# A change to a kernel

A Trainium2 kernel in Tile for eight cores. Each change is traced through the code before it is run; then its result is given, and at the end why.

## The inputs

From the reference program:

~~~python
kernel_name = 'mk_flamingo_gated_d1_seqx_r8_84c938'
~~~

The reference program's inputs, by name, type and shape, before any split over the cores:

~~~text
x: bfloat16 [32, 128, 128]
ctx_1024: bfloat16 [32, 128, 128]
g_xattn: bfloat16 [1]
g_ffn: bfloat16 [1]
L0_xattn_W_qkv: bfloat16 [128, 384]
L0_xattn_b_qkv: bfloat16 [384]
L0_xattn_W_out: bfloat16 [128, 128]
L0_xattn_b_out: bfloat16 [128]
L0_ffn_Wg: bfloat16 [128, 8]
L0_ffn_W1: bfloat16 [8, 128, 512]
L0_ffn_b1: bfloat16 [8, 512]
L0_ffn_W2: bfloat16 [8, 512, 128]
L0_ffn_b2: bfloat16 [8, 128]
~~~

## The kernel

This version passes the check below.

~~~python
import ml_dtypes
import numpy as np
import concourse.bass as bass
from concourse import mybir
from concourse.kernels.custom_comms.operand import get_peer_info
from concourse.libnrt import ArmIdentity
ALL = ("core_a", "core_b", "hbm")
F32, BF16, U32, I16, I32 = mybir.dt.float32, mybir.dt.bfloat16, mybir.dt.uint32, mybir.dt.int16, mybir.dt.int32
AF, OP, AX = mybir.ActivationFunctionType, mybir.AluOpType, mybir.AxisListType
NB = 4
H, HD = 16, 8
E, FF, CAP = 8, 512, 512
C = 128
C2 = 32
TINY, HUGE = 1e-25, 1e25
EPS = 1e-5
SCALE = HD ** -0.5
def input_shard_spec():
    return {"x": (ALL, None, None), "ctx_1024": (ALL, None, None)}
def host_consts():
    e = np.arange(8)
    bf = np.zeros((128, 132), np.float32)
    bf[:, :128] = np.eye(128)
    bf[np.arange(128), 128 + (np.arange(128) // 8) % 4] = 1.0
    tri = np.zeros((128, 392), np.float32)
    tok = np.array([2 * (p % 64) + p // 64 for p in range(128)])
    tri[:, 0:128] = E * (tok[:, None] < tok[None, :])
    tri[:, 128:256] = E
    tri[:, 256:384] = np.eye(128) - 1.0 / 128
    tri[0, 384:392] = e
    f = np.zeros((128, 18), np.float32)
    f[:, 0:8] = e
    f[:, 8:16] = np.arange(128)[:, None] * E + e
    for i in range(2):
        f[:, 16 + i] = (C + np.arange(128) % C2) * E + 4 * i + np.arange(128) // C2
    slots = (np.arange(C)[None, :] * E + e[:, None]).reshape(1, -1)
    return bf, tri, f, slots
def kernel(tc, ins, outs):
    nc = tc.nc
    out = outs[0]
    phys = {ArmIdentity(k, n=128).logical: ArmIdentity(k, n=128).pa for k in range(128)}
    bfc, tric, fc, slotc = host_consts()
    b16 = ml_dtypes.bfloat16
    c_bf = nc.inline_tensor(bfc.astype(b16))
    c_tri = nc.inline_tensor(tric.astype(b16))
    c_f = nc.inline_tensor(fc)
    c_idf = nc.inline_tensor(np.eye(128, dtype=np.float32))
    c_io = nc.inline_tensor(slotc.astype(np.int16))
    c_lt = nc.inline_tensor(np.tril(np.ones((8, 8), np.float32), -1))
    ET = mybir.EngineType
    with tc.sbuf_pool(name="sb", bufs=1) as sb, tc.sbuf_pool(name="wk", bufs=3) as wk, \
         tc.psum_pool(name="psO", bufs=1) as psO, tc.psum_pool(name="psM", bufs=2) as psM, tc.psum_pool(name="psA", bufs=4) as psA, \
         tc.manual_schedule(engines={ET.PE, ET.Activation, ET.DVE, ET.Pool}):
        T = lambda shape, dt, nm: sb.tile(shape, dt, name=nm)
        pm = lambda shape, dt: psM.tile(shape, dt, name="pm")
        po = lambda shape, dt: psO.tile(shape, dt, name="o")
        pl = lambda shape, dt: psO.tile(shape, dt, name="l")
        def mm(o, lhsT, rhs, start=True, stop=True):
            nc.tensor.matmul(o, lhsT=lhsT, rhs=rhs, start=start, stop=stop)
        ctx, x = T([128, NB, 128], BF16, "ctx"), T([128, NB, 136], BF16, "x")
        cb, tri = T([128, 132], BF16, "cb"), T([128, 392], BF16, "tri")
        wqkv, cf = T([128, 384], BF16, "wqkv"), T([128, 18], F32, "cf")
        bqkv, bout, brow = T([128, 3], BF16, "bqkv"), T([128, 1], BF16, "bout"), T([1, 128], BF16, "brow")
        g2, wout, wg = T([128, 2], BF16, "g2"), T([128, 128], BF16, "wout"), T([128, E], BF16, "wg")
        bb, crow = T([128, 128], BF16, "bb"), T([128, 136], BF16, "crow")
        idf, io = T([128, 128], F32, "idf"), T([128, E * C], I16, "io")
        lt = T([128, 8], F32, "lt")
        w1 = [T([128, 4, FF], BF16, f"w1_{i}") for i in range(2)]
        w2 = [T([128, 4, 4, 128], BF16, f"w2_{i}") for i in range(2)]
        epst, onet, wm = T([128, 1], F32, "epst"), T([128, 1], F32, "onet"), T([128, 512], BF16, "wm")
        va = T([128, NB, H, HD + 1], BF16, "va")
        nc.vector.memset(wm[:], 0.0)
        nc.vector.memset(epst[:], EPS)
        nc.vector.memset(onet[:], 1.0)
        nc.vector.memset(x[:, :, 128:136], 0.0)
        nc.vector.memset(crow[:], 0.0)
        nc.vector.memset(bb[:], 0.0)
        nc.vector.memset(va[:, :, :, HD:HD + 1], 1.0)
        xv = ins["x"].rearrange("b (m i) d -> i m b d", i=2)
        for i in range(2):
            nc.sync.dma_start(out=x[64 * i:64 * i + 64, :, 0:128], in_=xv[i])
        nc.gpsimd.dma_start(out=cb[:], in_=c_bf[:, :])
        nc.sync.dma_start(out=ctx[:], in_=ins["ctx_1024"].rearrange("b n d -> n b d"))
        nc.scalar.preload_act_table_set("natural_log_exp_and_others")
        nc.gpsimd.dma_start(out=g2[:, 0:1], in_=ins["g_xattn"].rearrange("(o g) -> o g", o=1).to_broadcast([128, 1]))
        nc.gpsimd.dma_start(out=brow[:], in_=ins["L0_xattn_b_out"].rearrange("(o p) -> o p", o=1))
        nc.sync.dma_start(out=wqkv[:], in_=ins["L0_xattn_W_qkv"][:, :])
        nc.gpsimd.dma_start(out=g2[:, 1:2], in_=ins["g_ffn"].rearrange("(o g) -> o g", o=1).to_broadcast([128, 1]))
        nc.sync.dma_start(out=bqkv[:], in_=ins["L0_xattn_b_qkv"].rearrange("(t p) -> p t", p=128))
        nc.sync.dma_start(out=wout[:], in_=ins["L0_xattn_W_out"][:, :])
        nc.sync.dma_start(out=tri[:], in_=c_tri[:, :])
        nc.sync.dma_start(out=wg[:], in_=ins["L0_ffn_Wg"][:, :])
        nc.sync.dma_start(out=bout[:], in_=ins["L0_xattn_b_out"].rearrange("(p o) -> p o", o=1))
        nc.sync.dma_start(out=cf[:], in_=c_f[:, :])
        nc.sync.dma_start(out=io[:], in_=c_io[:, :].to_broadcast([128, E * C]))
        nc.sync.dma_start(out=idf[:], in_=c_idf[:, :])
        nc.sync.dma_start(out=bb[0:32], in_=ins["L0_ffn_b1"].rearrange("e (j p) -> (e j) p", p=128))
        nc.sync.dma_start(out=bb[32:40], in_=ins["L0_ffn_b2"][:, :])
        for i in range(2):
            nc.sync.dma_start(out=w1[i][:], in_=ins["L0_ffn_W1"][4 * i:4 * i + 4].rearrange("e p f -> p e f"))
            nc.sync.dma_start(out=w2[i][:], in_=ins["L0_ffn_W2"][4 * i:4 * i + 4].rearrange("e (j p) h -> p e j h", p=128))
        pid = nc.sync.partition_id()
        nc.sync.dma_start(out=lt[:], in_=c_lt[bass.ds(pid, 1), :].to_broadcast([128, 8]))
        ident, cmask = cb[:, 0:128], cb[:, 128:132]
        ustrict, ones8, center = tri[:, 0:128], tri[:, 128:256], tri[:, 256:384]
        off_row = tri[:, 384:392]
        row = lambda k: ident[:, k:k + 1].to_broadcast([128, 128])
        iota8, pe8, pe2 = cf[:, 0:8], cf[:, 8:16], cf[:, 16:18]
        mv, rs = T([128, NB, 2], F32, "mv"), T([128, NB], F32, "rs")
        mv2, rs2 = T([128, NB, 2], F32, "mv2"), T([128, NB], F32, "rs2")
        xh, qT, qx = T([128, NB, 128], BF16, "xh"), T([128, NB, 128], BF16, "qT"), T([128, NB, 4, 128], BF16, "qx")
        bqkv_f, cmf, bqm = T([128, 3], F32, "bqkv_f"), T([128, 4], F32, "cmf"), T([128, 4], F32, "bqm")
        kT, ctxT = T([128, NB * 128], BF16, "kT"), T([128, NB * 128], BF16, "ctxT")
        xT = T([128, NB + 1, 128], BF16, "xT")
        x1 = T([128, NB, 136], F32, "x1")
        xh2 = T([128, NB, 128], BF16, "xh2")
        mx, mi = T([128, NB, 8], F32, "mx"), T([128, NB, 8], U32, "mi")
        oh, lgs = T([128, NB, E], BF16, "oh"), T([128, NB, E], F32, "lgs")
        sl = T([128, NB], F32, "sl")
        P = T([128, NB, E * C], BF16, "P")
        PT = T([128, E, NB * 128], BF16, "PT")
        nm, b1f = T([128, NB], F32, "nm"), T([128, 4 * E], F32, "b1f")
        recs, odd, odds = T([128, NB, H], F32, "recs"), T([128, NB * H], F32, "odd"), T([128, NB * H], BF16, "odds")
        def rstd(r, m, lo, hi):
            nc.scalar.activation(out=r[:, lo:hi], in_=m[:, lo:hi, 1], func=AF.Ln, bias=epst[:])
            nc.scalar.activation(out=r[:, lo:hi], in_=r[:, lo:hi], func=AF.Exp, scale=-0.5)
        def norm(eng, dst, src, m, r, b):
            eng.tensor_scalar(out=dst, in0=src, scalar1=m[:, b, 0:1], scalar2=r[:, b:b + 1], op0=OP.subtract, op1=OP.mult)
        pa = lambda shape, dt: psA.tile(shape, dt, name="a")
        def filler(n, cols=256):
            w = pa([128, 512], F32)
            for _ in range(n):
                mm(w[:, 0:cols], wm[:, 0:128], wm[:, 0:cols])
        def kbias(lo, hi):
            nc.scalar.activation(out=kT[:, lo:hi], in_=kp[:, lo:hi], func=AF.Identity, bias=bqkv_f[:, 1:2])
        def mask_q(b, n):
            nc.gpsimd.tensor_tensor(out=qx[:, b, 0:n], in0=qT[:, b].unsqueeze(1).to_broadcast([128, n, 128]), in1=cmask[:, 0:n].unsqueeze(2).to_broadcast([128, n, 128]), op=OP.mult)
        pts, os_, ats, opls = {}, {}, {}, {}
        def scores(b, r):
            s = pa([128, 512], F32)
            mm(s[:], kT[32 * r:32 * r + 32, b * 128:(b + 1) * 128], qx[32 * r:32 * r + 32, b].rearrange("p c q -> p (c q)"))
            pt = wk.tile([128, 4, 128], BF16, name="pt", bufs=8)
            nc.scalar.activation(out=pt[:].rearrange("p h q -> p (h q)"), in_=s[:], func=AF.Exp, scale=SCALE)
            pts[b, r] = pt
        filler(9)
        qp0, ctp0, ctp1 = [pa([128, 128], F32) for _ in range(2)], pm([128, 128], BF16), pm([128, NB - 1, 128], BF16)
        kp = po([128, NB * 128], F32)
        xhT = T([128, NB, 128], BF16, "xhT")
        tg = T([128, 2], F32, "tg")
        woutl, boutg = T([128, 136], BF16, "woutl"), T([128, 1], BF16, "boutg")
        wgh, wgl = T([128, E], BF16, "wgh"), T([128, E], BF16, "wgl")
        def stats2(a, b):
            st = [wk.tile([128, 6], F32, name="st") for _ in range(2)]
            for k, c in enumerate((a, b)):
                nc.vector.bn_stats(out=st[k][:], in_=x[:, c, 0:128])
            for k, c in enumerate((a, b)):
                nc.vector.bn_aggr(out=mv[:, c], in_=st[k][:])
        nc.gpsimd.tensor_scalar(out=tg[:], in0=g2[:], scalar1=40.0, scalar2=2.0, op0=OP.min, op1=OP.mult)
        stats2(0, 1)
        rstd(rs, mv, 0, 2)
        nc.vector.tensor_copy(out=cmf[:], in_=cmask)
        stats2(2, 3)
        nc.tensor.transpose(ctp0[:], ctx[:, 0], ident)
        for b in range(1, NB):
            nc.tensor.transpose(ctp1[:, b - 1], ctx[:, b], ident)
        for b in range(2):
            norm(nc.vector, xh[:, b], x[:, b, 0:128], mv, rs, b)
        wtp = pl([128, NB, 128], BF16)
        for b in range(NB):
            nc.tensor.transpose(wtp[:, b], x[:, b, 0:128], ident)
        xtp = pa([128, 2, 128], BF16)
        nc.tensor.transpose(xtp[:, 0], xh[:, 0], ident)
        nc.scalar.activation(out=ctxT[:, 0:128], in_=ctp0[:], func=AF.Copy)
        nc.scalar.activation(out=tg[:], in_=tg[:], func=AF.Exp)
        nc.scalar.activation(out=rs[:, 2:4], in_=mv[:, 2:4, 1], func=AF.Ln, bias=epst[:])
        nc.scalar.activation(out=tg[:], in_=tg[:], func=AF.Ln, bias=onet[:])
        nc.scalar.activation(out=rs[:, 2:4], in_=rs[:, 2:4], func=AF.Exp, scale=-0.5)
        nc.scalar.activation(out=tg[:], in_=tg[:], func=AF.Exp, scale=-1.0)
        nc.scalar.activation(out=ctxT[:, 128:512], in_=ctp1[:].rearrange("p b n -> p (b n)"), func=AF.Copy)
        nc.tensor.transpose(xtp[:, 1], xh[:, 1], ident)
        nc.vector.tensor_copy(out=bqkv_f[:], in_=bqkv[:])
        nc.vector.tensor_scalar(out=bqm[:], in0=cmf[:], scalar1=bqkv_f[:, 0:1], scalar2=None, op0=OP.mult)
        mm(kp[:, 0:128], wqkv[:, 128:256], ctxT[:, 0:128])
        nc.vector.tensor_copy(out=xhT[:, 0], in_=xtp[:, 0])
        for i in range(2):
            mm(qp0[i][:], wqkv[:, 0:128], xhT[:, 0])
        kbias(0, 128)
        nc.vector.tensor_copy(out=xhT[:, 1], in_=xtp[:, 1])
        qp1 = pm([128, 128], F32)
        mm(qp1[:], wqkv[:, 0:128], xhT[:, 1])
        for c in (0, 2):
            nc.vector.tensor_scalar(out=qx[:, 0, c], in0=qp0[0][:], scalar1=bqkv_f[:, 0:1], scalar2=cmf[:, c:c + 1], op0=OP.add, op1=OP.mult)
        for c in (1, 3):
            nc.scalar.activation(out=qx[:, 0, c], in_=qp0[1][:], func=AF.Identity, bias=bqm[:, c:c + 1], scale=cmf[:, c:c + 1])
        vp = pa([128, NB, 128], F32)
        for b in range(NB):
            mm(vp[:, b], ctxT[:, b * 128:(b + 1) * 128], wqkv[:, 256:384])
        mm(kp[:, 128:512], wqkv[:, 128:256], ctxT[:, 128:512])
        norm(nc.gpsimd, xh[:, 2], x[:, 2, 0:128], mv, rs, 2)
        nc.scalar.activation(out=va[:, :, :, 0:HD], in_=vp[:].rearrange("p b (h d) -> p b h d", d=HD), func=AF.Copy)
        for r in range(4):
            scores(0, r)
        nc.gpsimd.tensor_scalar(out=tg[:], in0=tg[:], scalar1=-2.0, scalar2=1.0, op0=OP.mult, op1=OP.add)
        nc.gpsimd.tensor_scalar(out=crow[0:1, 0:128], in0=brow[:], scalar1=tg[0:1, 0:1], scalar2=None, op0=OP.mult)
        nc.gpsimd.tensor_scalar(out=boutg[:], in0=bout[:], scalar1=tg[:, 0:1], scalar2=None, op0=OP.mult)
        nc.gpsimd.tensor_scalar(out=woutl[:, 0:128], in0=wout[:], scalar1=tg[:, 0:1], scalar2=None, op0=OP.mult)
        def kbias_v(lo, hi):
            nc.vector.tensor_scalar(out=kT[:, lo:hi], in0=kp[:, lo:hi], scalar1=bqkv_f[:, 1:2], scalar2=None, op0=OP.add)
        def q_of(b, ps):
            nc.vector.tensor_scalar(out=qT[:, b], in0=ps, scalar1=bqkv_f[:, 0:1], scalar2=None, op0=OP.add)
        def mask_v(b, lo=0):
            for c in range(lo, 4):
                nc.vector.tensor_scalar(out=qx[:, b, c], in0=qT[:, b], scalar1=cmf[:, c:c + 1], scalar2=None, op0=OP.mult)
        q_of(1, qp1[:])
        mask_v(1)
        kbias_v(128, 256)
        def turn_x(b):
            xtp = pm([128, 128], BF16)
            nc.tensor.transpose(xtp[:], xh[:, b], ident)
            nc.vector.tensor_copy(out=xhT[:, b], in_=xtp[:])
        def q_rows(b):
            qp = pm([128, 128], F32)
            mm(qp[:], wqkv[:, 0:128], xhT[:, b])
            return qp
        norm(nc.vector, xh[:, 3], x[:, 3, 0:128], mv, rs, 3)
        turn_x(2)
        qp2 = q_rows(2)
        kbias_v(256, 512)
        q_of(2, qp2[:])
        mask_q(2, 2)
        mask_v(2, 2)
        scores(1, 0)
        scores(1, 1)
        turn_x(3)
        scores(1, 2)
        scores(1, 3)
        qp3 = q_rows(3)
        wgp, wotp = po([128, 16], F32), pm([128, 128], BF16)
        mm(wgp[:, 0:8], center, wg[:])
        nc.tensor.transpose(wotp[:], wout[:], ident)
        nc.vector.tensor_copy(out=xT[:, 1:NB + 1], in_=wtp[:])
        q_of(3, qp3[:])
        mask_q(3, 4)
        nc.vector.tensor_copy(out=wgh[:], in_=wgp[:, 0:8])
        nc.vector.tensor_copy(out=xT[:, 0], in_=wotp[:])
        nc.vector.tensor_tensor(out=wgl[:], in0=wgp[:, 0:8], in1=wgh[:], op=OP.subtract)
        def av(b, r, alloc=po):
            if r == 0:
                os_[b] = alloc([128, H, HD + 1], F32)
            for h in range(4 * r, 4 * r + 4):
                mm(os_[b][:, h], pts[b, r][:, h % 4], va[:, b, h])
        def recip(b):
            nc.vector.reciprocal(out=recs[:, b], in_=os_[b][:, :, HD])
        def soft(b):
            at = wk.tile([128, H, HD], BF16, name="at")
            nc.vector.tensor_tensor(out=at[:], in0=os_[b][:, :, 0:HD], in1=recs[:, b].unsqueeze(2).to_broadcast([128, H, HD]), op=OP.mult)
            ats[b] = at
        def turn(b):
            atp = pm([128, 128], BF16)
            nc.tensor.transpose(atp[:], ats[b][:].rearrange("p h d -> p (h d)"), ident)
            ats[b] = atp
        def turned(b, act=False):
            atT = wk.tile([128, 128], BF16, name="atT")
            if act:
                nc.scalar.activation(out=atT[:], in_=ats[b][:], func=AF.Identity, bias=bqkv_f[:, 2:3])
            else:
                nc.vector.tensor_scalar(out=atT[:], in0=ats[b][:], scalar1=bqkv_f[:, 2:3], scalar2=None, op0=OP.add)
            ats[b] = atT
        def proj(b, alloc=pl):
            opl = alloc([128, 136], F32)
            mm(opl[:], row(0), crow[:], stop=False)
            mm(opl[:], ident, x[:, b], start=False, stop=False)
            mm(opl[:, 128:136], xT[:, 1 + b], wgh[:], start=False, stop=False)
            mm(opl[:, 128:136], xT[:, 1 + b], wgl[:], start=False, stop=False)
            mm(opl[:], ats[b][:], woutl[:], start=False)
            opls[b] = opl
        def top(b):
            nc.vector.max(out=mx[:, b], in_=opls[b][:, 128:136])
        def top_at(b):
            nc.vector.max_index(out=mi[:, b], in_max=mx[:, b], in_values=opls[b][:, 128:136])
        def hot(b):
            nc.vector.tensor_tensor(out=oh[:, b], in0=iota8, in1=mi[:, b, 0:1].to_broadcast([128, E]), op=OP.is_equal)
        sts = {}
        def stat(b):
            sts[b] = wk.tile([128, 6], F32, name="st")
            nc.vector.bn_stats(out=sts[b][:], in_=opls[b][:, 0:128])
        def aggr(b):
            nc.vector.bn_aggr(out=mv2[:, b], in_=sts[b][:])
        def keep(b):
            nc.scalar.activation(out=x1[:, b], in_=opls[b][:], func=AF.Copy)
            nc.scalar.activation(out=nm[:, b:b + 1], in_=mv2[:, b, 0:1], func=AF.Copy, scale=-1.0)
            rstd(rs2, mv2, b, b + 1)
        def norm3(eng, b):
            eng.tensor_scalar(out=xh2[:, b], in0=x1[:, b, 0:128], scalar1=nm[:, b:b + 1], scalar2=rs2[:, b:b + 1], op0=OP.add, op1=OP.mult)
        def rank(b):
            pp = pm([128, E], F32)
            mm(pp[:], row(0), off_row, stop=False)
            for b2 in range(b):
                mm(pp[:], ones8, oh[:, b2], start=False, stop=False)
            mm(pp[:], ustrict, oh[:, b], start=False)
            return pp
        def place(b, pp):
            so = wk.tile([128, E], F32, name="so")
            nc.vector.tensor_tensor_reduce(out=so[:], in0=pp[:], in1=oh[:, b], scale=1.0, scalar=0.0, op0=OP.mult, op1=OP.add, accum_out=sl[:, b:b + 1])
        def spread(b, n=1):
            for i in range(n):
                w = slice(i * E * C // n, (i + 1) * E * C // n)
                nc.vector.tensor_scalar(out=P[:, b, w], in0=io[:, w], scalar1=sl[:, b:b + 1], scalar2=None, op0=OP.is_equal)
        def gather(b, xsp):
            for i in range(2):
                mm(xsp[i][:], xh2[:, b], P[:, b, i * 512:(i + 1) * 512], start=(b == 0), stop=(b == NB - 1))
        scores(2, 0)
        scores(2, 1)
        for r in range(4):
            av(0, r)
        scores(2, 2)
        scores(2, 3)
        wop = pm([128, 16], F32)
        mm(wop[:, 0:8], xT[:, 0], wgh[:], stop=False)
        mm(wop[:, 0:8], xT[:, 0], wgl[:], start=False)
        mm(wop[:, 8:16], boutg[:].to_broadcast([128, 128]), wgh[:])
        recip(0)
        soft(0)
        nc.vector.tensor_scalar(out=woutl[:, 128:136], in0=wop[:, 0:8], scalar1=tg[:, 0:1], scalar2=None, op0=OP.mult)
        nc.vector.tensor_copy(out=crow[0:1, 128:136], in_=wop[0:1, 8:16])
        turn(0)
        turned(0)
        scores(3, 0)
        scores(3, 1)
        for r in range(4):
            av(1, r)
        scores(3, 2)
        scores(3, 3)
        proj(0)
        recip(1)
        soft(1)
        turn(1)
        turned(1)
        for r in range(4):
            av(2, r, pa)
        top(0)
        top_at(0)
        hot(0)
        proj(1, po)
        for r in range(4):
            av(3, r, pa)
        recip(2)
        stat(0)
        soft(2)
        aggr(0)
        pp0 = rank(0)
        keep(0)
        norm3(nc.gpsimd, 0)
        turn(2)
        place(0, pp0)
        turned(2)
        recip(3)
        top(1)
        soft(3)
        top_at(1)
        spread(0)
        hot(1)
        stat(1)
        proj(2)
        turn(3)
        turned(3, act=True)
        pp1 = rank(1)
        top(2)
        aggr(1)
        keep(1)
        norm3(nc.gpsimd, 1)
        top_at(2)
        place(1, pp1)
        hot(2)
        spread(1)
        stat(2)
        xsp = [pa([128, 512], F32) for _ in range(2)]
        proj(3, pa)
        pp2 = rank(2)
        top(3)
        aggr(2)
        keep(2)
        norm3(nc.gpsimd, 2)
        nc.gpsimd.tensor_scalar(out=odd[:], in0=recs[:].rearrange("p b h -> p (b h)"), scalar1=TINY, scalar2=HUGE, op0=OP.max, op1=OP.min)
        nc.gpsimd.tensor_tensor(out=odd[:], in0=odd[:], in1=recs[:].rearrange("p b h -> p (b h)"), op=OP.subtract)
        nc.gpsimd.tensor_scalar(out=odds[:], in0=odd[:], scalar1=0.0, scalar2=1.0, op0=OP.is_equal, op1=OP.subtract)
        stat(3)
        top_at(3)
        place(2, pp2)
        hot(3)
        aggr(3)
        keep(3)
        gather(0, xsp)
        pp3 = rank(3)
        for _ in range(2):
            mm(xsp[1][:, 0:256], wm[:, 0:128], wm[:, 0:256], start=False, stop=False)
        spread(2)
        place(3, pp3)
        gather(1, xsp)
        spread(3, 2)
        norm3(nc.vector, 3)
        gather(2, xsp)
        cnt = T([128, E + 1], F32, "cnt")
        sink = T([128, NB * H], F32, "sink")
        def count(cp):
            mm(cp[:, E:], ones8, odds[:], stop=False)
            for b in range(NB):
                mm(cp[:, 0:E], ones8, oh[:, b], start=False, stop=(b == NB - 1))
            nc.scalar.activation(out=cnt[:, 0:E], in_=cp[:, 0:E], func=AF.Copy)
            nc.scalar.activation(out=sink[:], in_=cp[:, E:], func=AF.Copy, scale=-1.0, accum_out=cnt[:, E:E + 1])
        xs = [T([128, 4, C], BF16, f"xs{i}") for i in range(2)]
        slr = T([128, NB * 128], I16, "slr")
        def rows(xsp):
            nc.scalar.activation(out=xs[0][:].rearrange("p e s -> p (e s)"), in_=xsp[0][:], func=AF.Copy)
            nc.vector.tensor_copy(out=xs[1][:].rearrange("p e s -> p (e s)"), in_=xsp[1][:])
        slp_ = {}
        def slot_rows(step):
            if step == 0:
                slp_[0] = po([128, NB, 128], F32)
                for b in range(NB):
                    mm(slp_[0][:, b], sl[:, b:b + 1].to_broadcast([128, 128]), idf[:])
            else:
                nc.scalar.activation(out=slr[:], in_=slp_[0][:].rearrange("p b n -> p (b n)"), func=AF.Copy)
        gather(3, xsp)
        rows(xsp)
        btp = pm([128, 128], BF16)
        nc.tensor.transpose(btp[:], bb[:], ident)
        nc.scalar.activation(out=b1f[:], in_=btp[:, 0:32], func=AF.Copy)
        count(pl([128, E + NB * H], F32))
        alls = [T([128, 8, 2, 128], BF16, f"all{t}") for t in range(2)]
        cnts = [T([128, 8, E + 1], F32, f"cnts{i}") for i in range(2)]
        ys, most = T([128, E, 128], BF16, "ys"), T([128, 1], I32, "most")
        lm, gm = T([128, 1], F32, "lm"), T([128, 1], F32, "gm")
        fin = [T([128, 128], BF16, f"fin{t}") for t in range(NB)]
        gs, coef = T([128, NB], F32, "gs"), T([128, NB], F32, "coef")
        with tc.collective(replica_groups=[list(range(8))], shared_outs=[a[:] for a in cnts + alls], sems=4) as cc:
            def tell(i):
                inc = cc.remote_dma_broadcast_einops(cnts[i][:], cnt[:], remote_sem=cc.sems[3 * i], repeat="R p f -> S p R f")
                nc.gpsimd.tensor_tensor(out=lgs[:], in0=x1[:, :, 128:136], in1=mx[:, :, 0:1].to_broadcast([128, NB, E]), op=OP.subtract)
                nc.gpsimd.tensor_tensor(out=lgs[:], in0=lgs[:], in1=rs2[:].unsqueeze(2).to_broadcast([128, NB, E]), op=OP.mult)
                return inc
            inc = tell(0)
            hid_ = {}
            def up(e):
                z = pa([128, 4, C], F32)
                for j in range(4):
                    mm(z[:, j], w1[e // 4][:, e % 4, j * 128:(j + 1) * 128], xs[e // 4][:, e % 4], start=(j == 0), stop=(j == 3))
                hid_[e] = z
            def relu(e):
                z, hid = hid_[e], wk.tile([128, 4, C], BF16, name="hid", bufs=8)
                for j in range(4):
                    bias = b1f[:, 4 * e + j:4 * e + j + 1]
                    if e % 2:
                        nc.scalar.activation(out=hid[:, j], in_=z[:, j], func=AF.Relu, bias=bias)
                    else:
                        nc.vector.tensor_scalar(out=hid[:, j], in0=z[:, j], scalar1=bias, scalar2=0.0, op0=OP.add, op1=OP.max)
                hid_[e] = hid
            def down(p):
                y = pm([128, 2, 128], F32)
                for i in range(2):
                    e = 2 * p + i
                    mm(y[:, i], row(32 + e), bb[:], stop=False)
                    for j in range(4):
                        mm(y[:, i], hid_[e][:, j], w2[e // 4][:, e % 4, j], start=False, stop=(j == 3))
                nc.scalar.activation(out=ys[:, 2 * p:2 * p + 2], in_=y[:], func=AF.Copy)
            def unsort(p):
                for i in range(2):
                    e = 2 * p + i
                    for t in range(NB):
                        mm(u[:, t], PT[:, e, t * 128:(t + 1) * 128], ys[:, e], start=(e == 0 and t == 0), stop=False)
            def masks(eng, lo, hi):
                for e in range(lo, hi):
                    eng.tensor_scalar(out=PT[:, e], in0=slr[:], scalar1=pe8[:, e:e + 1], scalar2=None, op0=OP.is_equal)
            cw, base, pg = T([128, 8, E], F32, "cw"), T([128, E], F32, "base"), T([128, NB, E], F32, "pg")
            kp_ = T([128, NB], F32, "keep")
            def gate_a(i, inc):
                cc.wait_inc(cc.sems[3 * i], inc, acquire=[cnts[i][:]])
                nc.gpsimd.tensor_tensor(out=cw[:], in0=cnts[i][:, :, 0:E], in1=lt[:].unsqueeze(2).to_broadcast([128, 8, E]), op=OP.mult)
                nc.vector.reduce_sum(out=gs[:], in_=lgs[:], axis=AX.X)
                if i == 0:
                    nc.vector.reduce_max(out=lm[:], in_=cnt[:, 0:E], axis=AX.X)
                    nc.vector.reduce_max(out=gm[:], in_=cnts[0][:, :, E], axis=AX.X)
                nc.vector.reduce_sum(out=base[:], in_=cw[:].rearrange("p r e -> p e r"), axis=AX.X)
                nc.vector.reciprocal(out=gs[:], in_=gs[:])
                if i == 0:
                    nc.vector.scalar_tensor_tensor(out=most[:], in0=gm[:], scalar=1000.0, in1=lm[:], op0=OP.mult, op1=OP.add)
            def gate_b():
                nc.gpsimd.tensor_tensor(out=base[:], in0=base[:], in1=iota8, op=OP.subtract)
                nc.gpsimd.tensor_tensor(out=pg[:], in0=oh[:], in1=base[:].unsqueeze(1).to_broadcast([128, NB, E]), op=OP.mult)
                nc.vector.reduce_sum(out=kp_[:], in_=pg[:], axis=AX.X)
                nc.gpsimd.tensor_tensor(out=kp_[:], in0=kp_[:], in1=sl[:], op=OP.add)
                nc.gpsimd.tensor_scalar(out=kp_[:], in0=kp_[:], scalar1=float(E * CAP), scalar2=tg[:, 1:2], op0=OP.is_lt, op1=OP.mult)
                nc.gpsimd.tensor_tensor(out=coef[:], in0=kp_[:], in1=gs[:], op=OP.mult)
            for e in range(4):
                up(e)
            slot_rows(0)
            relu(0)
            relu(1)
            slot_rows(1)
            relu(2)
            relu(3)
            nc.scalar.activation(out=lgs[:], in_=lgs[:], func=AF.Exp)
            masks(nc.vector, 0, 2)
            down(0)
            up(4)
            relu(4)
            up(5)
            up(6)
            relu(5)
            down(1)
            masks(nc.vector, 2, 4)
            up(7)
            relu(6)
            relu(7)
            gate_a(0, inc)
            masks(nc.gpsimd, 6, 8)
            masks(nc.vector, 4, 6)
            gate_b()
            u = pl([128, NB, 128], F32)
            unsort(0)
            down(2)
            unsort(1)
            down(3)
            load = nc.values_load(most[0:1, 0:1], engines=(ET.PE, ET.DVE, ET.Activation, ET.Pool, ET.SP), min_val=0, max_val=2 ** 30, skip_runtime_bounds_check_because="only compared, never an address")
            outv = out.rearrange("(r T t) (m i) d -> T (t m) r (i d)", T=2, t=2, i=2)
            def finish():
                unsort(2)
                for t in range(NB):
                    for e in range(6, E):
                        mm(u[:, t], PT[:, e, t * 128:(t + 1) * 128], ys[:, e], start=False, stop=(e == E - 1 and t == NB - 1))
                for t in range(NB):
                    nc.vector.scalar_tensor_tensor(out=fin[t][:], in0=u[:, t], scalar=coef[:, t:t + 1], in1=x1[:, t, 0:128], op0=OP.mult, op1=OP.add)
                for t in range(NB):
                    for i in range(2):
                        o, f = alls[t // 2][64 * (t % 2):64 * (t % 2) + 64, 0, i], fin[t][64 * i:64 * i + 64]
                        if t < 2:
                            nc.scalar.activation(out=o, in_=f, func=AF.Copy)
                        else:
                            nc.vector.tensor_copy(out=o, in_=f)
                for arm in tc.SwitchCoreId([ET.Pool, ET.SP], n=128):
                    r = arm.logical % 8
                    if r:
                        peer = get_peer_info(arm.pa, phys[arm.logical - r])
                        for t in range(NB):
                            for i in range(2):
                                cc.remote_dma(alls[t // 2][64 * (t % 2):64 * (t % 2) + 64, r, i], fin[t][64 * i:64 * i + 64], remote_sem=cc.sems[1 + t // 2], pid=peer.peer_pid, routing_id=peer.peer_routing_id, dma_engine_mask=peer.peer_dma_mask)
                    else:
                        n = 4 * sum(bin(get_peer_info(phys[arm.logical + s], arm.pa).peer_dma_mask).count("1") for s in range(1, 8))
                        for h in range(2):
                            cc.wait_inc(cc.sems[1 + h], n, acquire=[alls[h][:]])
                            for g in range(2):
                                nc.sync.dma_start(out=outv[h][:, 4 * g:4 * g + 4], in_=alls[h][:, 4 * g:4 * g + 4].rearrange("p r i d -> p r (i d)"))
            def spare():
                slk = wk.tile([128, NB], F32, name="slk")
                nc.vector.tensor_scalar(out=slk[:], in0=sl[:], scalar1=float(-E * C), scalar2=None, op0=OP.add)
                xk = pa([128, 512], F32)
                for b in range(NB):
                    nc.vector.tensor_scalar(out=Pk[:, b, 0:E * C2].rearrange("p (e s) -> p e s", e=E), in0=io[:].rearrange("p (e s) -> p e s", e=E)[:, :, 0:C2], scalar1=slk[:, b:b + 1], scalar2=None, op0=OP.is_equal)
                    mm(xk[:, 0:E * C2], xh2[:, b], Pk[:, b, 0:E * C2], start=(b == 0), stop=(b == NB - 1))
                nc.scalar.activation(out=xsk[:, 0:2].rearrange("p e s -> p (e s)"), in_=xk[:, 0:E * C2], func=AF.Copy)
                xv2 = xsk[:, 0:2].rearrange("p e (f s) -> p (e f) s", s=C2)
                for i in range(2):
                    nc.vector.tensor_scalar(out=Pk[:, i, 512:1024], in0=slr[:], scalar1=pe2[:, i:i + 1], scalar2=None, op0=OP.is_equal)
                z = [pa([128, 512], F32) for _ in range(2)]
                for i in range(2):
                    mm(z[i][:].rearrange("p (k s) -> p k s", s=C2), bb[:], ident[:, 16 * i:16 * i + 16].unsqueeze(2).to_broadcast([128, 16, C2]), stop=False)
                    for e in range(4 * i, 4 * i + 4):
                        for j in range(4):
                            o = (e % 4 * 4 + j) * C2
                            mm(z[i][:, o:o + C2], w1[i][:, e % 4, j * 128:(j + 1) * 128], xv2[:, e], start=False, stop=(e % 4 == 3 and j == 3))
                hk = wk.tile([128, 2, 512], BF16, name="hk")
                nc.scalar.activation(out=hk[:, 0], in_=z[0][:], func=AF.Relu)
                nc.vector.tensor_scalar(out=hk[:, 1], in0=z[1][:], scalar1=0.0, scalar2=None, op0=OP.max)
                y, of = pm([128, 2, 128], F32), wk.tile([128, 2, 4, C2], BF16, name="of")
                nc.vector.tensor_copy(out=of[:].rearrange("p i e s -> p (i e) s"), in_=ident[:, 32:40].unsqueeze(2).to_broadcast([128, 8, C2]))
                for i in range(2):
                    mm(y[:, i], of[:, i].rearrange("p e s -> p (e s)"), bb[:], stop=False)
                    for e in range(4):
                        for j in range(4):
                            o = (e * 4 + j) * C2
                            mm(y[C2 * e:C2 * e + C2, i], hk[:, i, o:o + C2], w2[i][:, e, j], start=False, stop=(j == 3))
                yk = wk.tile([128, 2, 128], BF16, name="yk")
                nc.scalar.activation(out=yk[:], in_=y[:], func=AF.Copy)
                for i in range(2):
                    for t in range(NB):
                        mm(u[:, t], Pk[:, i, 512 + t * 128:640 + t * 128], yk[:, i], start=False, stop=False)
            def more(k):
                slk, pek = wk.tile([128, NB], F32, name="slk"), wk.tile([128, E], F32, name="pek")
                nc.vector.tensor_scalar(out=slk[:], in0=sl[:], scalar1=float(-k * E * C), scalar2=None, op0=OP.add)
                nc.vector.tensor_scalar(out=pek[:], in0=pe8, scalar1=float(k * E * C), scalar2=None, op0=OP.add)
                xk = [pa([128, 512], F32) for _ in range(2)]
                for b in range(NB):
                    nc.vector.tensor_scalar(out=Pk[:, b], in0=io[:], scalar1=slk[:, b:b + 1], scalar2=None, op0=OP.is_equal)
                    for i in range(2):
                        mm(xk[i][:], xh2[:, b], Pk[:, b, i * 512:(i + 1) * 512], start=(b == 0), stop=(b == NB - 1))
                for i in range(2):
                    nc.scalar.activation(out=xsk[:, 4 * i:4 * i + 4].rearrange("p e s -> p (e s)"), in_=xk[i][:], func=AF.Copy)
                for e in range(E):
                    z = pa([128, 512], F32)
                    mm(z[:].rearrange("p (j s) -> p j s", j=4), bb[:], ident[:, 4 * e:4 * e + 4].unsqueeze(2).to_broadcast([128, 4, C]), stop=False)
                    for j in range(4):
                        mm(z[:, j * C:(j + 1) * C], w1[e // 4][:, e % 4, j * 128:(j + 1) * 128], xsk[:, e], start=False, stop=(j == 3))
                    hk = wk.tile([128, 2, 512], BF16, name="hk")
                    nc.scalar.activation(out=hk[:, 0], in_=z[:], func=AF.Relu)
                    y = pm([128, 128], F32)
                    mm(y[:], row(32 + e), bb[:], stop=False)
                    for j in range(4):
                        mm(y[:], hk[:, 0, j * C:(j + 1) * C], w2[e // 4][:, e % 4, j], start=False, stop=(j == 3))
                    yk, pk = wk.tile([128, 2, 128], BF16, name="yk"), wk.tile([128, NB * 128], BF16, name="pk")
                    nc.scalar.activation(out=yk[:, 0], in_=y[:], func=AF.Copy)
                    nc.vector.tensor_scalar(out=pk[:], in0=slr[:], scalar1=pek[:, e:e + 1], scalar2=None, op0=OP.is_equal)
                    for t in range(NB):
                        mm(u[:, t], pk[:, t * 128:(t + 1) * 128], yk[:, 0], start=False, stop=False)
            def exact(b, r):
                s = pa([128, 4, 128], F32)
                for h in range(4):
                    mm(s[:, h], qx[32 * r:32 * r + 32, b, h], kT[32 * r:32 * r + 32, b * 128:(b + 1) * 128])
                m = wk.tile([128, 4], F32, name="m")
                nc.vector.reduce_max(out=m[:], in_=s[:], axis=AX.X)
                nc.vector.tensor_scalar(out=m[:], in0=m[:], scalar1=-SCALE, scalar2=None, op0=OP.mult)
                pq = wk.tile([128, 4, 128], BF16, name="pq")
                for h in range(4):
                    nc.scalar.activation(out=pq[:, h], in_=s[:, h], func=AF.Exp, bias=m[:, h:h + 1], scale=SCALE)
                pp = pa([128, 4, 128], BF16)
                for h in range(4):
                    nc.tensor.transpose(pp[:, h], pq[:, h], ident)
                pts[b, r] = wk.tile([128, 4, 128], BF16, name="ptx")
                nc.scalar.activation(out=pts[b, r][:], in_=pp[:], func=AF.Copy)
            def redo():
                for b in range(NB):
                    for r in range(4):
                        exact(b, r)
                        av(b, r, pm)
                    recip(b)
                    soft(b)
                    turn(b)
                    turned(b)
                    proj(b, pm)
                    top(b)
                    top_at(b)
                    hot(b)
                    stat(b)
                    aggr(b)
                    keep(b)
                    place(b, rank(b))
                    spread(b)
                    norm3(nc.vector, b)
                count(pm([128, E + NB * H], F32))
                inc2 = tell(1)
                xsp2 = [pa([128, 512], F32) for _ in range(2)]
                for b in range(NB):
                    gather(b, xsp2)
                rows(xsp2)
                slot_rows(0)
                slot_rows(1)
                nc.scalar.activation(out=lgs[:], in_=lgs[:], func=AF.Exp)
                masks(nc.vector, 0, E)
                mm(u[:].rearrange("p t h -> p (t h)"), wm[:, 0:128], wm[:], start=False)
                for p in range(E // 2):
                    for e in (2 * p, 2 * p + 1):
                        up(e)
                        relu(e)
                    down(p)
                    if p < 2:
                        unsort(p)
                gate_a(1, inc2)
                gate_b()
            Pk, xsk = T([128, NB, E * C], BF16, "Pk"), T([128, E, C], BF16, "xsk")
            with tc.If(load <= E * C) as fits:
                finish()
            with fits.Else():
                with tc.If(load <= E * (C + C2)) as close:
                    spare()
                with close.Else():
                    with tc.If(load > E * NB * 128):
                        redo()
                    for k in range(1, NB):
                        more(k)
                finish()
~~~

## The check

Each version is built for the chip and then run in the instruction-level simulator with its race detector on. The run must end, and the outputs must be finite and agree with the reference within bounds. A version can fail by a data race, a semaphore race, a deadlock, NaN or inf, wrong values, a read of memory that it has not written, or a refusal by the build. The simulator fills memory that was never written with NaN and refuses most reads of bytes that still belong to an earlier tile. Tile gives a tile its slot at its first write; tiles of one tag take their slots in the order in which the code first writes them, while other ready work may be reordered; a deadlock over slots is found when the kernel is built. The race detector takes semaphore waits and drains, with what follows from them, as order. Queue order serves between TensorE's matmuls and transposes, except in the row-tile case below; on another engine it does not order a compute instruction's write after an earlier compute instruction's read, whatever the distance. It also counts as data races, when nothing orders them, two engines on one PSUM bank and 32-partition quadrant, reads included; two matmuls from different row tiles of one tiling mode into one bank and quadrant; and two Pool instructions in which different Q7 cores both read or both write the same 16 partitions, the cores being counted from each operand's start partition. A wait on an engine's compute instruction covers its earlier compute instructions. Most reads of SBUF or PSUM bytes last written under another tensor's name are refused, padding included.

## Change 1, to the kernel above

~~~diff
--- before.py
+++ after.py
@@ -115,7 +115,7 @@
         x1 = T([128, NB, 136], F32, "x1")
         xh2 = T([128, NB, 128], BF16, "xh2")
         mx, mi = T([128, NB, 8], F32, "mx"), T([128, NB, 8], U32, "mi")
-        oh, lgs = T([128, NB, E], BF16, "oh"), T([128, NB, E], F32, "lgs")
+        oh = T([128, NB, E], BF16, "oh")
         sl = T([128, NB], F32, "sl")
         P = T([128, NB, E * C], BF16, "P")
         PT = T([128, E, NB * 128], BF16, "PT")
@@ -414,11 +414,12 @@
             nc.scalar.activation(out=xs[0][:].rearrange("p e s -> p (e s)"), in_=xsp[0][:], func=AF.Copy)
             nc.vector.tensor_copy(out=xs[1][:].rearrange("p e s -> p (e s)"), in_=xsp[1][:])
         slp_ = {}
-        def slot_rows(step):
+        def slot_rows(step, alloc=po):
             if step == 0:
-                slp_[0] = po([128, NB, 128], F32)
+                slp_[0] = alloc([128, NB, 128], F32)
                 for b in range(NB):
-                    mm(slp_[0][:, b], sl[:, b:b + 1].to_broadcast([128, 128]), idf[:])
+                    o = slp_[0][:, b // 2 * 2:b // 2 * 2 + 2, b % 2 * 64:b % 2 * 64 + 64]
+                    mm(o, sl[:, b:b + 1].to_broadcast([128, 128]), idf[:].rearrange("p (i m) -> p i m", i=2))
             else:
                 nc.scalar.activation(out=slr[:], in_=slp_[0][:].rearrange("p b n -> p (b n)"), func=AF.Copy)
         gather(3, xsp)
@@ -427,17 +428,34 @@
         nc.tensor.transpose(btp[:], bb[:], ident)
         nc.scalar.activation(out=b1f[:], in_=btp[:, 0:32], func=AF.Copy)
         count(pl([128, E + NB * H], F32))
+        pk, pkp, x1p = T([128, NB, 17], F32, "pk"), T([128, NB, 17], F32, "pkp"), T([128, NB, 128], F32, "x1p")
+        def pair_x1():
+            for i in range(2):
+                for k in range(2):
+                    nc.sync.dma_start(out=x1p[64 * k:64 * k + 64].rearrange("p (h i) d -> p i h d", i=2)[:, i], in_=x1[64 * i:64 * i + 64].rearrange("p (h k) d -> p k h d", k=2)[:, k, :, 0:128])
+        def pair_small():
+            ps = pm([128, NB, 17], F32)
+            for i in range(2):
+                for k in range(2):
+                    mm(ps[64 * k:64 * k + 64].rearrange("p (h i) d -> p i h d", i=2)[:, i], idf[:, 64 * i:64 * i + 64], pk[:].rearrange("p (h k) d -> p k h d", k=2)[:, k])
+            nc.scalar.activation(out=pkp[:], in_=ps[:], func=AF.Copy)
+            nc.scalar.activation(out=pkp[:, :, 0:E], in_=pkp[:, :, 0:E], func=AF.Exp)
+        pair_x1()
         alls = [T([128, 8, 2, 128], BF16, f"all{t}") for t in range(2)]
+        dummy = T([128, 8, 8], BF16, "dummy")
         cnts = [T([128, 8, E + 1], F32, f"cnts{i}") for i in range(2)]
         ys, most = T([128, E, 128], BF16, "ys"), T([128, 1], I32, "most")
         lm, gm = T([128, 1], F32, "lm"), T([128, 1], F32, "gm")
-        fin = [T([128, 128], BF16, f"fin{t}") for t in range(NB)]
+        fin = T([128, NB, 128], BF16, "fin")
         gs, coef = T([128, NB], F32, "gs"), T([128, NB], F32, "coef")
-        with tc.collective(replica_groups=[list(range(8))], shared_outs=[a[:] for a in cnts + alls], sems=4) as cc:
+        with tc.collective(replica_groups=[list(range(8))], shared_outs=[a[:] for a in cnts + alls + [dummy]], sems=4) as cc:
             def tell(i):
                 inc = cc.remote_dma_broadcast_einops(cnts[i][:], cnt[:], remote_sem=cc.sems[3 * i], repeat="R p f -> S p R f")
-                nc.gpsimd.tensor_tensor(out=lgs[:], in0=x1[:, :, 128:136], in1=mx[:, :, 0:1].to_broadcast([128, NB, E]), op=OP.subtract)
-                nc.gpsimd.tensor_tensor(out=lgs[:], in0=lgs[:], in1=rs2[:].unsqueeze(2).to_broadcast([128, NB, E]), op=OP.mult)
+                lgs = pk[:, :, 0:E]
+                nc.gpsimd.tensor_tensor(out=lgs, in0=x1[:, :, 128:136], in1=mx[:, :, 0:1].to_broadcast([128, NB, E]), op=OP.subtract)
+                nc.gpsimd.tensor_tensor(out=lgs, in0=lgs, in1=rs2[:].unsqueeze(2).to_broadcast([128, NB, E]), op=OP.mult)
+                nc.gpsimd.tensor_copy(out=pk[:, :, E:2 * E], in_=oh[:])
+                nc.gpsimd.tensor_copy(out=pk[:, :, 16], in_=sl[:])
                 return inc
             inc = tell(0)
             hid_ = {}
@@ -467,7 +485,7 @@
                 for i in range(2):
                     e = 2 * p + i
                     for t in range(NB):
-                        mm(u[:, t], PT[:, e, t * 128:(t + 1) * 128], ys[:, e], start=(e == 0 and t == 0), stop=False)
+                        mm(u[t // 2][:, t % 2], PT[:, e, t * 128:(t + 1) * 128], ys[:, e], start=(e == 0 and t % 2 == 0), stop=False)
             def masks(eng, lo, hi):
                 for e in range(lo, hi):
                     eng.tensor_scalar(out=PT[:, e], in0=slr[:], scalar1=pe8[:, e:e + 1], scalar2=None, op0=OP.is_equal)
@@ -476,19 +494,20 @@
             def gate_a(i, inc):
                 cc.wait_inc(cc.sems[3 * i], inc, acquire=[cnts[i][:]])
                 nc.gpsimd.tensor_tensor(out=cw[:], in0=cnts[i][:, :, 0:E], in1=lt[:].unsqueeze(2).to_broadcast([128, 8, E]), op=OP.mult)
-                nc.vector.reduce_sum(out=gs[:], in_=lgs[:], axis=AX.X)
                 if i == 0:
                     nc.vector.reduce_max(out=lm[:], in_=cnt[:, 0:E], axis=AX.X)
                     nc.vector.reduce_max(out=gm[:], in_=cnts[0][:, :, E], axis=AX.X)
                 nc.vector.reduce_sum(out=base[:], in_=cw[:].rearrange("p r e -> p e r"), axis=AX.X)
-                nc.vector.reciprocal(out=gs[:], in_=gs[:])
                 if i == 0:
                     nc.vector.scalar_tensor_tensor(out=most[:], in0=gm[:], scalar=1000.0, in1=lm[:], op0=OP.mult, op1=OP.add)
+            def gate_s():
+                nc.vector.reduce_sum(out=gs[:], in_=pkp[:, :, 0:E], axis=AX.X)
+                nc.vector.reciprocal(out=gs[:], in_=gs[:])
             def gate_b():
                 nc.gpsimd.tensor_tensor(out=base[:], in0=base[:], in1=iota8, op=OP.subtract)
-                nc.gpsimd.tensor_tensor(out=pg[:], in0=oh[:], in1=base[:].unsqueeze(1).to_broadcast([128, NB, E]), op=OP.mult)
+                nc.gpsimd.tensor_tensor(out=pg[:], in0=pkp[:, :, E:2 * E], in1=base[:].unsqueeze(1).to_broadcast([128, NB, E]), op=OP.mult)
                 nc.vector.reduce_sum(out=kp_[:], in_=pg[:], axis=AX.X)
-                nc.gpsimd.tensor_tensor(out=kp_[:], in0=kp_[:], in1=sl[:], op=OP.add)
+                nc.gpsimd.tensor_tensor(out=kp_[:], in0=kp_[:], in1=pkp[:, :, 16], op=OP.add)
                 nc.gpsimd.tensor_scalar(out=kp_[:], in0=kp_[:], scalar1=float(E * CAP), scalar2=tg[:, 1:2], op0=OP.is_lt, op1=OP.mult)
                 nc.gpsimd.tensor_tensor(out=coef[:], in0=kp_[:], in1=gs[:], op=OP.mult)
             for e in range(4):
@@ -499,7 +518,7 @@
             slot_rows(1)
             relu(2)
             relu(3)
-            nc.scalar.activation(out=lgs[:], in_=lgs[:], func=AF.Exp)
+            pair_small()
             masks(nc.vector, 0, 2)
             down(0)
             up(4)
@@ -512,11 +531,12 @@
             up(7)
             relu(6)
             relu(7)
+            gate_s()
             gate_a(0, inc)
             masks(nc.gpsimd, 6, 8)
             masks(nc.vector, 4, 6)
             gate_b()
-            u = pl([128, NB, 128], F32)
+            u = [pl([128, 2, 128], F32), po([128, 2, 128], F32)]
             unsort(0)
             down(2)
             unsort(1)
@@ -525,29 +545,27 @@
             outv = out.rearrange("(r T t) (m i) d -> T (t m) r (i d)", T=2, t=2, i=2)
             def finish():
                 unsort(2)
+                for h in range(2):
+                    for e in range(6, E):
+                        for i in range(2):
+                            t = 2 * h + i
+                            mm(u[h][:, i], PT[:, e, t * 128:(t + 1) * 128], ys[:, e], start=False, stop=(e == E - 1 and i == 1))
                 for t in range(NB):
-                    for e in range(6, E):
-                        mm(u[:, t], PT[:, e, t * 128:(t + 1) * 128], ys[:, e], start=False, stop=(e == E - 1 and t == NB - 1))
-                for t in range(NB):
-                    nc.vector.scalar_tensor_tensor(out=fin[t][:], in0=u[:, t], scalar=coef[:, t:t + 1], in1=x1[:, t, 0:128], op0=OP.mult, op1=OP.add)
-                for t in range(NB):
-                    for i in range(2):
-                        o, f = alls[t // 2][64 * (t % 2):64 * (t % 2) + 64, 0, i], fin[t][64 * i:64 * i + 64]
-                        if t < 2:
-                            nc.scalar.activation(out=o, in_=f, func=AF.Copy)
-                        else:
-                            nc.vector.tensor_copy(out=o, in_=f)
+                    nc.vector.scalar_tensor_tensor(out=fin[:, t], in0=u[t // 2][:, t % 2], scalar=coef[:, t:t + 1], in1=x1p[:, t], op0=OP.mult, op1=OP.add)
+                for h in range(2):
+                    nc.scalar.activation(out=alls[h][:, 0], in_=fin[:, 2 * h:2 * h + 2], func=AF.Copy)
                 for arm in tc.SwitchCoreId([ET.Pool, ET.SP], n=128):
                     r = arm.logical % 8
                     if r:
                         peer = get_peer_info(arm.pa, phys[arm.logical - r])
-                        for t in range(NB):
-                            for i in range(2):
-                                cc.remote_dma(alls[t // 2][64 * (t % 2):64 * (t % 2) + 64, r, i], fin[t][64 * i:64 * i + 64], remote_sem=cc.sems[1 + t // 2], pid=peer.peer_pid, routing_id=peer.peer_routing_id, dma_engine_mask=peer.peer_dma_mask)
+                        send = lambda o, i, sem: cc.remote_dma(o, i, remote_sem=sem, pid=peer.peer_pid, routing_id=peer.peer_routing_id, dma_engine_mask=peer.peer_dma_mask)
+                        send(dummy[:, r], ident[:, 0:8], cc.sems[1])
+                        for h in range(2):
+                            send(alls[h][:, r], fin[:, 2 * h:2 * h + 2], cc.sems[1 + h])
                     else:
-                        n = 4 * sum(bin(get_peer_info(phys[arm.logical + s], arm.pa).peer_dma_mask).count("1") for s in range(1, 8))
+                        n = sum(bin(get_peer_info(phys[arm.logical + s], arm.pa).peer_dma_mask).count("1") for s in range(1, 8))
                         for h in range(2):
-                            cc.wait_inc(cc.sems[1 + h], n, acquire=[alls[h][:]])
+                            cc.wait_inc(cc.sems[1 + h], n * (2 - h), acquire=[alls[h][:]])
                             for g in range(2):
                                 nc.sync.dma_start(out=outv[h][:, 4 * g:4 * g + 4], in_=alls[h][:, 4 * g:4 * g + 4].rearrange("p r i d -> p r (i d)"))
             def spare():
@@ -583,7 +601,7 @@
                 nc.scalar.activation(out=yk[:], in_=y[:], func=AF.Copy)
                 for i in range(2):
                     for t in range(NB):
-                        mm(u[:, t], Pk[:, i, 512 + t * 128:640 + t * 128], yk[:, i], start=False, stop=False)
+                        mm(u[t // 2][:, t % 2], Pk[:, i, 512 + t * 128:640 + t * 128], yk[:, i], start=False, stop=False)
             def more(k):
                 slk, pek = wk.tile([128, NB], F32, name="slk"), wk.tile([128, E], F32, name="pek")
                 nc.vector.tensor_scalar(out=slk[:], in0=sl[:], scalar1=float(-k * E * C), scalar2=None, op0=OP.add)
@@ -606,11 +624,11 @@
                     mm(y[:], row(32 + e), bb[:], stop=False)
                     for j in range(4):
                         mm(y[:], hk[:, 0, j * C:(j + 1) * C], w2[e // 4][:, e % 4, j], start=False, stop=(j == 3))
-                    yk, pk = wk.tile([128, 2, 128], BF16, name="yk"), wk.tile([128, NB * 128], BF16, name="pk")
+                    yk, pq = wk.tile([128, 2, 128], BF16, name="yk"), wk.tile([128, NB * 128], BF16, name="pk")
                     nc.scalar.activation(out=yk[:, 0], in_=y[:], func=AF.Copy)
-                    nc.vector.tensor_scalar(out=pk[:], in0=slr[:], scalar1=pek[:, e:e + 1], scalar2=None, op0=OP.is_equal)
+                    nc.vector.tensor_scalar(out=pq[:], in0=slr[:], scalar1=pek[:, e:e + 1], scalar2=None, op0=OP.is_equal)
                     for t in range(NB):
-                        mm(u[:, t], pk[:, t * 128:(t + 1) * 128], yk[:, 0], start=False, stop=False)
+                        mm(u[t // 2][:, t % 2], pq[:, t * 128:(t + 1) * 128], yk[:, 0], start=False, stop=False)
             def exact(b, r):
                 s = pa([128, 4, 128], F32)
                 for h in range(4):
@@ -646,16 +664,19 @@
                     spread(b)
                     norm3(nc.vector, b)
                 count(pm([128, E + NB * H], F32))
+                pair_x1()
                 inc2 = tell(1)
                 xsp2 = [pa([128, 512], F32) for _ in range(2)]
                 for b in range(NB):
                     gather(b, xsp2)
                 rows(xsp2)
-                slot_rows(0)
+                slot_rows(0, pm)
                 slot_rows(1)
-                nc.scalar.activation(out=lgs[:], in_=lgs[:], func=AF.Exp)
+                pair_small()
+                gate_s()
                 masks(nc.vector, 0, E)
-                mm(u[:].rearrange("p t h -> p (t h)"), wm[:, 0:128], wm[:], start=False)
+                for h in range(2):
+                    mm(u[h][:].rearrange("p t h -> p (t h)"), wm[:, 0:128], wm[:, 0:256], start=False)
                 for p in range(E // 2):
                     for e in (2 * p, 2 * p + 1):
                         up(e)
~~~

### Trace

1. The hunks in order:
   - `lgs` leaves `oh, lgs`.
   - `slot_rows` takes `alloc` and writes each batch as two 64-column pieces.
   - New SBUF tiles are `pk`, `pkp` [128,4,17] F32 and `x1p` [128,4,128] F32, with `pair_x1` (four SP DMAs) and `pair_small` (four matmuls into one `pm` tile, two ACT ops).
   - `dummy` [128,8,8] joins `shared_outs`, and `fin` becomes one tile.
   - `tell` writes `pk` columns 0:8, 8:16 and 16.
   - `u` becomes two tiles, tags "l" and "o". `unsort`, `finish`, `spare`, `more` and `redo` follow.
   - `gate_s` is split from `gate_a`, and `gate_b` reads `pkp`.
   - The sends become one dummy plus two per core, and the waits become `n * (2 - h)`.
   - `redo` adds `pair_x1`, `slot_rows(0, pm)`, `pair_small` and `gate_s`.

2. Layout. `xv` puts token 2m+i of batch b at partition 64i+m. `outv` wants partition 64k+m, batch 2h+k, free (i d). So row p=64k+m, column t=2h+i must hold the source row 64i+m of batch 2h+k. In `pair_x1`, the output `x1p[64k:64k+64]` viewed `p i h d` at `i` is [64,2,128]; the input is `x1[64i:64i+64]` at `k`, columns 0:128, also [64,2,128]. For i=0,k=1, rows 64..127 of columns t=0,2 come from rows 0..63 of batches 1,3, as required. For i=1,k=1, columns 1,3 come from rows 64..127. The four DMAs cover every byte of `x1p`, and partitions move on dim 0 only.

3. Does `slr` use the same permutation? For b=0, `o` is columns 0:2, sub-range 0:64. The right side `idf` viewed (i m) delivers `sl[64i+m, 0]` at (i, m). For b=3, columns 2:4, sub-range 64:128, it delivers batch 3 at t=2+i, p=64+m. Shapes are [128,2,64] on both sides. Each matmul starts its own group and nothing later adds to it, so clearing bits harms no data: the Trainium skill's PSUM page says `first_mm` clears bits and not data. `PT`, the `Pk` half in `spare`, and `pq` in `more` all come from `slr`, so `u` rows are in paired order.

4. `pair_small`. Stationary `idf[:, 64i:64i+64]` has K=128, M=64; the output at partitions 64k selects row 64i+m of batches k, k+2. This gives `pkp[64k+m, 2h+i] = pk[64i+m, 2h+k]`. Could the four `start=True` matmuls damage one another? Columns for i=0 and i=1 are disjoint, so i=1 clears bits over i=0 data that is never accumulated again. All use K=128, so they are one row tile, and TensorE order serves. The start partitions 0 and 64 match the output slices. Every one of the 4x17 columns on 128 partitions is written.

5. Who writes `pk` first? `tell(0)` runs before `pair_small`: two Pool ops on 0:8, a copy of `oh` to 8:16, a copy of `sl` to 16. No column is left NaN to be multiplied by identity zeros. All operands start at partition 0, so each Q7 core stays on its own 16 partitions. `lgs` is now a local view in `tell`; no printed line uses the old name. The `wk` tile named "pk" is in another pool, and the local in `more` is renamed.

6. Gates. `gate_s` sums `pkp[:, :, 0:8]` after the Exp, then inverts. `gate_b` uses paired `oh` and paired `sl`. `base` comes from counts made by `ones8`, equal on all partitions, so it needs no permutation. `coef` therefore matches `u` and `x1p` in `scalar_tensor_tensor`, which has one PSUM input.

7. Accumulation in `u`. `unsort(0)`: e=0,t=0 starts in `u[0]`; t=1 finds clear bits and overwrites; t=2 starts in `u[1]`; t=3 overwrites. e=1 onward adds. Two banks each receive one clear. In `redo`, the zero matmuls with `start=False` add 0, then the new `unsort(0)` restarts each bank in the same way.

8. Slots. psO has "l" and "o" (one each), psM two, psA four: eight banks. "o" goes kp, wgp, os_0, os_1, proj(1), `slp_[0]`, `u[1]`. `slp_[0]` is last read by `slot_rows(1)`, well before `unsort(0)`. Would `redo` ask for "o" while `u[1]` is live? `slot_rows(0, pm)` avoids that, and `av`, `proj`, `count` there use `pm`. pm order on the main path is btp, ps, y; btp is released by the `b1f` copy. In `redo` it is cp, slp, ps, y; each is read on ACT before a third is needed. No cycle appears.

9. Queue order on the main path. PE reaches the `pair_small` matmuls after `up(3)` and `slot_rows(0)`; they need Pool's `tell` ops, which need `keep(3)`, `hot(3)`, `place(3)`, all earlier. ACT runs relu(3), then the copy and Exp. DVE reaches `gate_s` after relu(6). Nothing in the chain waits on a later instruction.

10. Semaphores. Previously each sender issued four DMAs per semaphore and the wait was 4 x popcounts, so one DMA adds its popcount. Now sem 1 receives dummy plus half 0: 2n. Sem 2 receives half 1: n. `n * (2 - h)` gives 2n at h=0 and n at h=1. Could dummy increments stand in for data? Only the full total meets 2n, so both DMAs of all seven senders are in. No shortfall remains.

11. Remote shapes. `dummy[:, r]` is [128,8] BF16 and `ident[:, 0:8]` is [128,8], written by the `cb` load. `alls[h][:, r]` and `fin[:, 2h:2h+2]` are [128,2,128]. Senders use separate r. Nothing reads `dummy`. The `send` lambda is called while `peer` is current. Slot 0 comes from the ACT copy, disjoint from r≥1.

12. Redo hazards. `pair_x1` re-reads the rewritten `x1` and overwrites `x1p`; `pk` and `pkp` are rewritten under the same names, and Tile tracks these accesses. `x1p` is read only in `finish`, after whichever branch ran. DVE reads `u[0]` in its own bank while PE may finish `u[1]`. SBUF growth is under 3 KiB.

13. Weighing: no step leaves a fault. The riskiest new accesses are the fp32 matmul into partitions 64:128 and the shared count on sem 1. The first is closed by M=64 at a legal start with disjoint columns, the second by `n * (2 - h)` equalling the full total. Whether the builder objects to a shared tile never acquired is not shown. A pass is forecast.

Verdict before the run: it passes the check (chance of passing: 82 in 100).

### Result

The version passed the check.

## Why change 1 passed

A near version deadlocked:

~~~text
concourse.bass_interp.DeadlockException: Deadlock detected!
Tile o_1937 (needed by I-1938, InstMatmult from kernel.py::59) is waiting for a slot of tag 'o' (without tag= or offset=, a tile's tag is its name) of pool 'psO' (bufs=1); all of that tag's slots are held by o_786.
If the tiles on a line above must be live at the same time, raise bufs= for their tag or give some of them another tag.
Core 0, ins I-1939, InstMatmult from kernel.py::59 deadlocked waiting for instruction I-1938, InstMatmult from kernel.py::59 to start in instruction I-1939
[cut]
~~~

From that version to this one:

~~~diff
--- before.py
+++ after.py
@@ -415,7 +415,7 @@
             nc.vector.tensor_copy(out=xs[1][:].rearrange("p e s -> p (e s)"), in_=xsp[1][:])
         slp_ = {}
-        def slot_rows(step):
+        def slot_rows(step, alloc=po):
             if step == 0:
-                slp_[0] = po([128, NB, 128], F32)
+                slp_[0] = alloc([128, NB, 128], F32)
                 for b in range(NB):
                     o = slp_[0][:, b // 2 * 2:b // 2 * 2 + 2, b % 2 * 64:b % 2 * 64 + 64]
@@ -438,5 +438,5 @@
             for i in range(2):
                 for k in range(2):
-                    mm(ps[64 * k:64 * k + 64].rearrange("p (h i) d -> p i h d", i=2)[:, i], idf[64 * i:64 * i + 64, 64 * i:64 * i + 64], pk[64 * i:64 * i + 64].rearrange("p (h k) d -> p k h d", k=2)[:, k])
+                    mm(ps[64 * k:64 * k + 64].rearrange("p (h i) d -> p i h d", i=2)[:, i], idf[:, 64 * i:64 * i + 64], pk[:].rearrange("p (h k) d -> p k h d", k=2)[:, k])
             nc.scalar.activation(out=pkp[:], in_=ps[:], func=AF.Copy)
             nc.scalar.activation(out=pkp[:, :, 0:E], in_=pkp[:, :, 0:E], func=AF.Exp)
@@ -671,5 +671,5 @@
                     gather(b, xsp2)
                 rows(xsp2)
-                slot_rows(0)
+                slot_rows(0, pm)
                 slot_rows(1)
                 pair_small()
~~~

The place most likely to break was the single "o" slot of `psO`. The change splits `u` into `[pl([128, 2, 128], F32), po([128, 2, 128], F32)]`, so `u[1]` takes "o" and is still needed by `finish()`, which runs after `redo()`. Inside `redo()` the old `slot_rows(0)` would ask `po` for another "o" tile while `u[1]` holds the only slot. The near version's message says this: a matmul's tile `o_1937` waits for tag 'o' of 'psO' (bufs=1), held by `o_786`. By the code that is `u[1]`, since every other "o" tile has had its last read by then.

`slot_rows(0, pm)` with `alloc=po` as default sends that tile to the two `pm` slots instead. In `redo()` the "pm" tiles before it have been drained: the count tile by its two ACT copies, and `ps` and `y` follow with readers that do not wait on later tiles.

The same diff also changes `pair_small`'s operands from 64-row slices to `idf[:, 64 * i:64 * i + 64]` and the whole of `pk[:]`. That gives all four matmuls K=128, hence one row tile, in one bank. The near run stopped at build, so no run shows what the sliced form would have done.

On a chip. No chip run of this version is shown, and a pass in the simulator leaves that open.

The trace in hindsight. The forecast was right. Step 8 decided it: "`slot_rows(0, pm)` avoids that" is the line whose absence gives the near version's deadlock. Step 4 closed the row-tile question with K=128.

Step 12's "SBUF growth is under 3 KiB" holds. Per partition, `pk` and `pkp` add 288 bytes each (272 padded to a multiple of 32), `x1p` 2048 and `dummy` 128, 2752 in all; removing `lgs` saves 128, `fin` is unchanged at 1024, so the net is 2624 bytes.

The pass settles step 13's doubt about a shared tile never acquired, and step 10's count of 2n and n in the simulator.

To carry over. When a PSUM tile that outlives a conditional branch is moved to a single-slot tag, list every first write of that tag inside the branch, helpers called with default allocators included.
